# A change to a kernel

A Trainium2 kernel in Tile. Each change is traced through the code before it is run; then its result is given, and at the end why.

## The inputs

From the reference program:

~~~python
kernel_name = 'mk_xattn_ffn_d4_seqx_r8_67eef4'
~~~

The reference program's inputs, by name, type and shape:

~~~text
x: float32 [1, 1024, 128]
ctx_1024: float32 [1, 6404, 128]
mask_BxS2_bk0: bool [1, 6404]
L0_xattn_g1: float32 [128]
L0_xattn_b1: float32 [128]
L0_xattn_g2: float32 [128]
L0_xattn_b2: float32 [128]
L0_xattn_Wq: float32 [128, 1024]
L0_xattn_Wkv: float32 [128, 2048]
L0_xattn_Wout: float32 [1024, 128]
L0_ffn_gate_w: float32 [15, 128]
L0_ffn_fc1_w: float32 [15, 256, 128]
L0_ffn_fc1_b: float32 [15, 256]
L0_ffn_geglu_mult: float32 [15, 128]
L0_ffn_fc2_w: float32 [15, 128, 128]
L0_ffn_fc2_b: float32 [15, 128]
L0_ffn_s_fc1_w: float32 [512, 128]
L0_ffn_s_fc1_b: float32 [512]
L0_ffn_s_geglu_mult: float32 [256]
L0_ffn_s_fc2_w: float32 [128, 256]
L0_ffn_s_fc2_b: float32 [128]
L1_xattn_q_w: float32 [128, 128]
L1_xattn_q_b: float32 [128]
L1_xattn_k_w: float32 [128, 128]
L1_xattn_k_b: float32 [128]
L1_xattn_v_w: float32 [128, 128]
L1_xattn_v_b: float32 [128]
L1_xattn_out_w: float32 [128, 128]
L1_xattn_out_b: float32 [128]
L1_ffn_wr: float32 [128, 8]
L1_ffn_br: float32 [8]
L1_ffn_w1: float32 [8, 128, 512]
L1_ffn_b1: float32 [8, 512]
L1_ffn_w2: float32 [8, 512, 128]
L1_ffn_b2: float32 [8, 128]
L2_xattn_Wq: float32 [128, 128]
L2_xattn_Wk: float32 [128, 128]
L2_xattn_Wv: float32 [128, 128]
L2_xattn_Wo: float32 [128, 128]
L2_ffn_gate_w: float32 [512, 128]
L2_ffn_up_w: float32 [512, 128]
L2_ffn_down_w: float32 [128, 512]
L2_ffn_s_in: float32 [1]
L2_ffn_s_in_down: float32 [1]
L3_xattn_Wq: float32 [128, 128]
L3_xattn_bq: float32 [128]
L3_xattn_Wk: float32 [128, 128]
L3_xattn_bk: float32 [128]
L3_xattn_Wv: float32 [128, 128]
L3_xattn_bv: float32 [128]
L3_ffn_router_w: float32 [128, 8]
L3_ffn_w1: float32 [8, 128, 512]
L3_ffn_b1: float32 [8, 512]
L3_ffn_w2: float32 [8, 512, 128]
L3_ffn_b2: float32 [8, 128]
L3_ffn_gamma: float32 [8, 128]
L3_ffn_beta: float32 [8, 128]
~~~

## The kernel

This version passes the check below. Parts that the changes do not touch are left out, as marked.

~~~python
from contextlib import ExitStack
import numpy as np
import concourse.bass as bass
import concourse.tile as tile
from concourse import bass_isa, mybir
# ... lines 6 to 11 stand in the diff
AF = mybir.ActivationFunctionType
ALU = mybir.AluOpType
AX = mybir.AxisListType
PSUM = bass.MemoryType.PSUM
P = 128
S = 1024
NT = S // P
HALF = 512
D = 128
NC = 6404
NH = 16
# ... lines 23 to 25 left out
class Net:
    def __init__(self, ctx, tc, a, out):
        self.tc, self.nc, self.a, self.out = tc, tc.nc, a, out
        nc = self.nc
# ... lines 30 to 38 stand in the diff
        nc.vector.tensor_copy(self.identb, self.ident)
        self.ones = self.const.tile([P, P], F32, name="ones")
        nc.vector.memset(self.ones, 1.0)
        self.nhalf = self.const.tile([P, NT], F32, name="nhalf")
        nc.vector.memset(self.nhalf, -0.5)
        self.cols = self.const.tile([P, a["cols"].shape[1]], F32, name="cols")
# ... lines 45 to 47 left out
    def col(self, name, i=0, n=1):
        at = COLS[name][0] + i
        return self.cols[:, at : at + n]
    def o_tile(self):
        return self.ps_o.tile([P, 2, HALF], F32, tag="o", name="o_ps")
# ... lines 53 to 59 stand in the diff
        nc.vector.tensor_scalar_add(ve[:rows, :n], var, eps)
        r = self.small.tile([P, NT], F32, tag="rstd", name="rstd")
        nc.gpsimd.tensor_tensor(r[:rows, :n], ve[:rows, :n], self.nhalf[:rows, :n], ALU.pow)
        return r
    def stats(self, src, n, rows=P):
        nc = self.nc
        st = self.small.tile([P, NT, 6], F32, tag="st", name="st")
        mv = self.small.tile([P, NT, 2], F32, tag="mv", name="mv")
        for i in range(n):
            nc.vector.bn_stats(st[:rows, i], src[:rows, i])
            nc.vector.bn_aggr(mv[:rows, i], st[:rows, i])
        return mv
    def layernorm(self, dst, src, n, eps=1e-5, rows=P):
# ... lines 73 to 80 left out
    def transposed(self, src, n, rows=P):
# ... lines 82 to 87 left out
    def normed(self):
        nc = self.nc
        xn = self.xp.tile([P, NT, D], F32, tag="xn", name="xn")
        xnT = self.xp.tile([P, S], F32, tag="xnT", name="xnT")
        self.layernorm(xn, self.x, NT)
        for half in range(2):
            m = self.transposed(xn[:, 4 * half : 4 * half + 4], 4)
            nc.vector.tensor_copy(xnT[:, ts(half, HALF)], m)
        return xn, xnT
    def add_projected(self, attnT, w):
        nc = self.nc
        for half in range(2):
            y = self.m_tile()
            for i in range(4):
                nc.tensor.matmul(
                    y[:, ts(i, P)], attnT[:, ts(4 * half + i, P)], w, start=True, stop=True
                )
            xs = self.x[:, 4 * half : 4 * half + 4, :]
            nc.vector.tensor_tensor(xs, y.rearrange("p (t d) -> p t d", d=D), xs, ALU.add)
    def load_context(self, pool, dst):
        nc, ctxd = self.nc, self.a["ctx"]
        for c0, n in chunks(NC // P * P, 4 * P):
# ... lines 110 to 113 left out
            dst(raw, c0, n // P, P)
        tail = NC % P
        raw = pool.tile([P, 4, D], F32, tag="raw", name="raw")
        nc.sync.dma_start(
            out=raw[:tail, :1], in_=ctxd[NC - tail :].rearrange("(c p) d -> p c d", p=tail)
        )
        dst(raw, NC - tail, 1, tail)
    def attn0(self):
        nc, tc, a = self.nc, self.tc, self.a
        NK = NC + S
        DH = 64
        blocks = chunks(NK, HALF)
# ... lines 126 to 131 stand in the diff
            kTb = big.tile([66, NK], BF16, name="kTb")
            qa = [big.tile([66, S], F32, name=f"qa{i}") for i in range(2)]
            qb = big.tile([66, S], BF16, name="qb")
            v = [big.tile([P, len(keys), DH + 1], F32, name=f"v{i}") for i in range(2)]
            wq = big.tile([P, NH * DH], F32, name="wq0")
            wkv = big.tile([P, 2 * NH * DH], F32, name="wkv0")
            wout = big.tile([P, NH // 2, D], F32, name="wout0")
            nc.scalar.dma_start(out=wq, in_=a["L0_xattn_Wq"])
# ... lines 140 to 148 left out
            with tc.tile_pool(name="a0mask", bufs=2) as mp:
                W = NC // 4
                for at in range(0, NC, W):
                    m8 = mp.tile([1, W], U8, name="m8")
                    nc.sync.dma_start(out=m8, in_=a["mask"][:, at : at + W])
                    bias = mp.tile([1, W], F32, name="bias")
# ... lines 155 to 167 left out
            with tc.tile_pool(name="a0raw", bufs=3) as rawp:
                def normed_keys(raw, c0, n, rows):
                    xn = rawp.tile([P, 4, D], F32, tag="rawn", name="rawn")
                    self.layernorm(xn, raw, n, rows=rows)
                    m = self.transposed(xn, n, rows)
                    nc.scalar.activation(
                        kvT[:, c0 : c0 + n * rows], m[:, : n * rows], AF.Identity,
                        scale=self.col("g1"), bias=self.col("b1"),
                    )
                self.load_context(rawp, normed_keys)
            lat = self.xp.tile([P, NT, D], F32, tag="xn", name="lat")
            self.layernorm(lat, self.x, NT)
            latn = self.xp.tile([P, NT, D], F32, tag="xnT", name="latn")
            self.layernorm(latn, lat, NT)
            for half in range(2):
                m = self.transposed(latn[:, 4 * half : 4 * half + 4], 4)
                nc.scalar.activation(
                    kvT[:, NC + half * HALF : NC + (half + 1) * HALF], m, AF.Identity,
                    scale=self.col("g2"), bias=self.col("b2"),
                )
            pr = st.enter_context(tc.tile_pool(name="a0p", bufs=2))
            def prepare(h):
# ... lines 190 to 207 left out
                for g0, gn in chunks(len(keys), 8):
# ... lines 209 to 216 left out
                    full = gn if keys[g0 + gn - 1][1] == P else gn - 1
# ... lines 218 to 246 left out
            for h in range(NH):
# ... lines 248 to 250 left out
                def values(c, n, pt):
                    for half in range(2):
                        nc.tensor.matmul(
                            o[: DH + 1, half], vh[:n, c, :], pt[:n, half],
                            start=c == 0, stop=c == len(keys) - 1,
                        )
                last = None
                for c, (at, n) in enumerate(keys):
# ... lines 259 to 268 left out
                    last = (c, n, pt)
# ... lines 270 to 274 left out
                ob = pr.tile([DH + 1, 2, HALF], F32, tag="ob", name="ob")
# ... lines 276 to 291 left out
    def ranks_below(self, pool, sc, n, k):
        nc = self.nc
        later = pool.tile([P, n, n], F32, name="later")
# ... lines 295 to 307 left out
        flat = "p t e f -> p (t e f)"
# ... lines 309 to 311 left out
        sel = pool.tile([P, NT, n], F32, name="sel")
# ... lines 313 to 321 left out
    def exp_shifted(self, pool, lg, n, name):
        nc = self.nc
        mx = pool.tile([P, NT], F32, name=name + "mx")
# ... lines 325 to 337 left out
    def weights_transposed(self, pool, cw, n):
        nc = self.nc
        cT = pool.tile([n, S], F32, name="cT")
        for half in range(2):
            m = self.m_tile()
            for i in range(4):
                nc.tensor.transpose(m[:n, ts(i, P)], cw[:, 4 * half + i], self.ident)
            nc.vector.tensor_copy(cT[:, ts(half, HALF)], m[:n])
        return cT
    def add_weighted(self, y, half, cw, e):
        for i in range(4):
            t = 4 * half + i
            self.nc.vector.scalar_tensor_tensor(
                self.x[:, t], y[:, ts(i, P)], cw[:, t, e : e + 1], self.x[:, t], ALU.mult, ALU.add
            )
    def ffn0(self):
# ... lines 354 to 359 stand in the diff
            w1 = wp.tile([P, E, 256], F32, name="w1")
            w2 = wp.tile([P, E, D], F32, name="w2")
            sw1 = wp.tile([P, 512], F32, name="sw1")
# ... lines 363 to 375 left out
            xn, xnT = self.normed()
            sc = self.exp_shifted(wp, self.router(xnT, gw, E), E, "sc")
            self.over_sum(wp, sc, E, "scsum")
            sel = self.ranks_below(wp, sc, E, 3)
# ... lines 380 to 404 left out
            for half in range(2):
# ... lines 406 to 413 left out
                nc.vector.tensor_tensor(xs, y.rearrange("p (t d) -> p t d", d=D), xs, ALU.add)
            for e in range(E):
                act = geglu(
                    w1[:, e, :P], w1[:, e, P:], self.col("L0_b1", 2 * e), self.col("L0_b1", 2 * e + 1)
                )
                for half in range(2):
                    y = self.m_tile()
                    for i in range(4):
                        nc.tensor.matmul(
                            y[:, ts(i, P)], act[:, ts(4 * half + i, P)], w2[:, e],
                            start=True, stop=True,
                        )
# ... lines 426 to 579 stand in the diff
        for k in range(4):
            s = self.s_tile()
            for half in range(2):
                nc.tensor.matmul(
                    s[:, half], w1[:, ts(k, P)], xnT[:, ts(half, HALF)], start=True, stop=True
                )
            nc.scalar.activation(
                h[:, k], s.rearrange("p h q -> p (h q)"), AF.Gelu, bias=self.col(b1, 4 * e + k)
            )
        return h
    def expert_weights(self, wp, L, e):
        w1 = wp.tile([P, 512], F32, tag="w1", name="w1")
        w2 = wp.tile([P, 4, D], F32, tag="w2", name="w2")
        self.nc.sync.dma_start(out=w1, in_=self.a[f"L{L}_ffn_w1"][e])
        self.nc.scalar.dma_start(
            out=w2, in_=self.a[f"L{L}_ffn_w2"][e].rearrange("(k f) d -> f k d", f=P)
        )
        return w1, w2
    def ffn1(self):
# ... lines 599 to 604 stand in the diff
            wr = cp.tile([P, E], F32, name="wr")
            br = cp.tile([P, E], F32, name="br")
            b2 = cp.tile([E, D], F32, name="b2")
            nc.sync.dma_start(out=wr, in_=a["L1_ffn_wr"])
            nc.sync.dma_start(out=br, in_=a["L1_ffn_br"].partition_broadcast(P))
            nc.sync.dma_start(out=b2, in_=a["L1_ffn_b2"])
            xn, xnT = self.normed()
            sc = cp.tile([P, NT, E], F32, name="sc")
            nc.vector.tensor_tensor(
                sc, self.router(xnT, wr, E), br.unsqueeze(1).to_broadcast([P, NT, E]), ALU.add
# ... lines 615 to 618 left out
            for e in range(E):
                w1, w2 = self.expert_weights(wp, 1, e)
                h = self.hidden(hp, xnT, w1, "L1_b1", e)
                for half in range(2):
                    y = self.m_tile()
                    for i in range(4):
                        for k in range(4):
                            nc.tensor.matmul(
                                y[:, ts(i, P)], h[:, k, ts(4 * half + i, P)], w2[:, k],
# ... lines 628 to 630 left out
    def attn_heads(self, ctxT):
        nc, tc, a = self.nc, self.tc, self.a
# ... lines 633 to 638 stand in the diff
            kTb = big.tile([P, NC], BF16, name="kTb")
            qz = big.tile([P, 4, S], F32, name="qz")
            qn = big.tile([P, 4, S], BF16, name="qn")
            vz = [big.tile([P, 4 * 136], F32, name=f"vz{i}") for i in range(2)]
            wq = big.tile([P, 4, P], F32, name="wq")
            wk = big.tile([P, D], F32, name="wk")
            wv = big.tile([P, D], F32, name="wv")
            wo = big.tile([P, D], F32, name="wo")
            for t, name in ((wq, "wq"), (wk, "wk"), (wv, "wv"), (wo, "wo")):
# ... lines 648 to 650 left out
            xn, xnT = self.normed()
# ... lines 652 to 666 left out
            def rows(i):
                g = i % 4
                return i // 4, g, slice(32 * g, 32 * g + 32)
# ... lines 670 to 696 left out
            def least(step, low):
                n = step[2]
                mneg = pr.tile([P, HALF], BF16, tag="mneg", name="mneg")
# ... lines 700 to 716 left out
            def make_values(c, at, n):
                z = vz[c % 2]
                m = self.m_tile()
                nc.tensor.matmul(m[:n, :D], ctxT[:, at : at + n], wv, start=True, stop=True)
                dst = z.rearrange("p (j x) -> p j x", x=136)[:n, :, :P]
                dst = dst.rearrange("p j (g y) -> p j g y", y=32)[:, :, :, :8]
                src = m[:n, :D].rearrange("p (g j d) -> p j g d", g=4, j=4)
                for j in range(4):
                    nc.vector.tensor_copy(dst[:, j], src[:, j])
            def values(step, e):
                c, at, n, half = step
                if half == 0:
                    make_values(c, at, n)
                z = vz[c % 2]
                for i in range(NH):
                    j, g, r = rows(i)
                    nc.tensor.matmul(
                        o[r, half], z[:n, ds(P * j + 32 * g, 32)], e[:n, i],
                        start=c == 0 and j == 0, stop=c == len(keys) - 1 and j == 3,
                    )
            def new_low():
                return pr.tile([P, 2, HALF], F32, tag="low", name="low")
# ... lines 739 to 741 left out
            mneg = least(steps[0], low)
            done = None
            for i, step in enumerate(steps):
# ... lines 745 to 751 left out
                if after:
                    mneg = least(after, low)
# ... lines 754 to 758 left out
            ob = pr.tile([P, 2, HALF], F32, tag="ob", name="ob", bufs=1)
# ... lines 760 to 764 left out
        nc.vector.tensor_reduce(m, w, AX.X, ALU.max, apply_absolute_value=True)
# ... lines 766 to 774 left out
    def quantize(self, qp, w, n, gs, igs):
# ... lines 776 to 781 left out
        nc.vector.tensor_reduce(sc, wb, AX.X, ALU.max, apply_absolute_value=True)
# ... lines 783 to 793 left out
        big = [qp.tile([P, S], F32, tag=f"q{i}", name=f"q{i}")[:, :n] for i in range(2)]
# ... lines 795 to 804 left out
        nc.vector.scalar_tensor_tensor(t, mag, 2.5, t, ALU.is_ge, ALU.add)
        nc.vector.tensor_scalar_mul(t, t, 2.0)
        for mid in (1.75, 1.25, 0.75, 0.25):
            nc.vector.scalar_tensor_tensor(t, mag, mid, t, ALU.is_ge, ALU.add)
        nc.vector.tensor_scalar_mul(dq, dq, 0.5)
        tb = t.rearrange("p (b s) -> p b s", s=16)
        nc.vector.tensor_tensor(tb, tb, dq.unsqueeze(2).to_broadcast([P, nb, 16]), ALU.mult)
# ... lines 812 to 814 left out
        )
    def ffn2(self):
# ... lines 817 to 822 stand in the diff
            sin = sp.tile([P, 2], F32, name="sin")
            nc.sync.dma_start(out=sin[:, 0:1], in_=a["L2_ffn_s_in"].partition_broadcast(P))
            nc.sync.dma_start(out=sin[:, 1:2], in_=a["L2_ffn_s_in_down"].partition_broadcast(P))
# ... lines 826 to 838 left out
            for name, w in raw.items():
                flat = w.rearrange("p k d -> p (k d)")
                gs = self.global_scale(sp, flat, name + "m")
                self.quantize(qp, flat, FF, gs, self.inverse(sp, gs, name + "i"))
                wT[name] = sp.tile([P, FF], F32, name=name + "T")
                nc.vector.tensor_copy(wT[name], self.transposed(w, 4))
            xn = self.xp.tile([P, NT, D], F32, tag="xn", name="xn")
            self.layernorm(xn, self.x, NT)
            self.quantize(qp, xn.rearrange("p t d -> p (t d)"), S, sin[:, 0:1], isin[:, 0:1])
            xqT = self.xp.tile([P, S], F32, tag="xnT", name="xqT")
# ... lines 849 to 851 left out
            for t2 in range(NT // 2):
# ... lines 853 to 864 left out
                for i in range(2):
                    t = 2 * t2 + i
                    hT = hp.tile([P, FF], F32, tag="hT", name="hT")
                    nc.scalar.copy(
                        hT, self.transposed(h[:, i].rearrange("p (k d) -> p k d", d=P), 4)
                    )
                    y = self.m_tile()
                    for k in range(4):
                        nc.tensor.matmul(
                            y[:, :D], hT[:, ts(k, P)], wT["down"][:, ts(k, P)],
                            start=k == 0, stop=k == 3,
                        )
                    nc.vector.tensor_tensor(self.x[:, t], y[:, :D], self.x[:, t], ALU.add)
    def ffn3(self):
# ... lines 879 to 884 stand in the diff
            wr = cp.tile([P, E], F32, name="wr")
            b2 = cp.tile([1, E, D], F32, name="b2")
# ... lines 887 to 891 left out
            nc.scalar.dma_start(out=gam, in_=a["L3_ffn_gamma"].partition_broadcast(P))
            xn, xnT = self.normed()
            lg = cp.tile([P, NT, E], F32, name="lg")
            nc.vector.tensor_copy(lg, self.router(xnT, wr, E))
            sel = self.ranks_below(cp, lg, E, 2)
# ... lines 897 to 901 left out
            for e in range(E):
# ... lines 903 to 905 left out
                for half in range(2):
# ... lines 907 to 914 left out
                    tt = slice(4 * half, 4 * half + 4)
# ... lines 916 to 927 left out
                nc.vector.tensor_tensor(
                    res, res, gam[:, e : e + 1].to_broadcast([P, NT, D]), ALU.mult
                )
                nc.vector.tensor_tensor(self.x, self.x, res, ALU.add)
    def run(self, stages):
# ... lines 933 to 936 left out
            self.ffn0()
        with ExitStack() as st:
# ... lines 939 to 945 stand in the diff
                    self.load_context(rawp, keep)
            if 2 in stages:
                self.attn_softmax(ctxT, 1, a["L1_bo"])
            if 3 in stages:
                self.ffn1()
            if 4 in stages:
                self.attn_heads(ctxT)
            if 5 in stages:
                self.ffn2()
            if 6 in stages:
                self.attn_softmax(ctxT, 3)
        if 7 in stages:
            self.ffn3()
        nc.sync.dma_start(out=self.out.rearrange("(t p) d -> p t d", p=P), in_=self.x)
# ... lines 960 to 967 stand in the diff
        "L0_b1": i["L0_ffn_fc1_b"].reshape(30, P).T,
# ... lines 969 to 979 stand in the diff
    for name, p in parts.items():
# ... lines 981 to 1002 stand in the diff
    for h in range(NH):
        out[:, 8 * h : 8 * h + 8, h % 4] = w[8 * h : 8 * h + 8].T
# ... lines 1005 to 1021 stand in the diff
        "L0_gateT": i["L0_ffn_gate_w"].T,
        "L0_w1T": i["L0_ffn_fc1_w"].transpose(2, 0, 1),
# ... lines 1024 to 1036 stand in the diff
        "L0_xattn_Wq", "L0_xattn_Wkv", "L0_xattn_Wout", "L1_ffn_wr", "L1_ffn_br", "L1_ffn_w1",
        "L1_ffn_w2", "L1_ffn_b2", "L2_ffn_gate_w", "L2_ffn_up_w", "L2_ffn_down_w", "L2_ffn_s_in",
        "L2_ffn_s_in_down", "L3_ffn_router_w", "L3_ffn_w1", "L3_ffn_w2", "L3_ffn_b2",
# ... lines 1040 to 1042 left out
    return {k: np.ascontiguousarray(v) for k, v in out.items()}
def program(nc, ins, stages=frozenset(range(8))):
    aps = {
        k: nc.dram_tensor(f"in_{k}", v.shape, mybir.dt.from_np(v.dtype), kind="ExternalInput").ap()
# ... lines 1047 to 1059 left out
~~~

## The check

Each version is built for the chip and then run in the instruction-level simulator with its race detector on. The run must end, and the outputs must be finite and agree with the reference within bounds. A version can fail by a data race, a semaphore race, a deadlock, NaN or inf, wrong values, a read of memory that it has not written, or a refusal by the build. The simulator fills memory that was never written with NaN and refuses most reads of bytes that still belong to an earlier tile. Tile gives a tile its slot at its first write; tiles of one tag take their slots in the order in which the code first writes them, while other ready work may be reordered; a deadlock over slots is found when the kernel is built.

## Change 1, to the kernel above

~~~diff
--- before.py
+++ after.py
@@ -6,6 +6,7 @@
 from concourse.bass import ds, ts
 from concourse.masks import make_identity
 F32 = mybir.dt.float32
+F32R = mybir.dt.float32r
 BF16 = mybir.dt.bfloat16
 I32 = mybir.dt.int32
 U8 = mybir.dt.uint8
@@ -30,9 +31,7 @@
         self.const = ctx.enter_context(tc.tile_pool(name="const", bufs=1))
         self.small = ctx.enter_context(tc.tile_pool(name="small", bufs=3))
         self.xp = ctx.enter_context(tc.tile_pool(name="xp", bufs=1))
-        self.ps_o = ctx.enter_context(tc.tile_pool(name="ps_o", bufs=1, space=PSUM))
-        self.ps_s = ctx.enter_context(tc.tile_pool(name="ps_s", bufs=2, space=PSUM))
-        self.ps_m = ctx.enter_context(tc.tile_pool(name="ps_m", bufs=2, space=PSUM))
+        self.ps_o = self.ps_s = self.ps_m = self.ps_pair = None
         self.ident = self.const.tile([P, P], F32, name="ident")
         make_identity(nc, self.ident)
         self.identb = self.const.tile([P, P], BF16, name="identb")
@@ -53,7 +52,17 @@
     def s_tile(self):
         return self.ps_s.tile([P, 2, HALF], F32, tag="s", name="s_ps")
     def m_tile(self):
+        if self.ps_pair is not None:
+            return self.pair_tile()[:, 0]
         return self.ps_m.tile([P, HALF], F32, tag="m", name="m_ps")
+    def pair_tile(self):
+        return self.ps_pair.tile([P, 2, HALF], F32, tag="pair", name="pair_ps")
+    def common_banks(self, st):
+        tc = self.tc
+        self.ps_pair = None
+        self.ps_o = st.enter_context(tc.tile_pool(name="ps_o", bufs=1, space=PSUM))
+        self.ps_s = st.enter_context(tc.tile_pool(name="ps_s", bufs=2, space=PSUM))
+        self.ps_m = st.enter_context(tc.tile_pool(name="ps_m", bufs=2, space=PSUM))
     def rstd(self, var, eps, n, rows=P):
         nc = self.nc
         ve = self.small.tile([P, NT], F32, tag="ve", name="ve")
@@ -126,6 +135,7 @@
         keys = chunks(NK, P)
         NB = len(blocks)
         with ExitStack() as st:
+            self.common_banks(st)
             big = st.enter_context(tc.tile_pool(name="a0big", bufs=1))
             kvT = big.tile([P, NK], F32, name="kvT")
             kT = [big.tile([66, NK], F32, name=f"kT{i}") for i in range(2)]
@@ -354,6 +364,7 @@
         nc, tc, a = self.nc, self.tc, self.a
         E = 15
         with ExitStack() as st:
+            self.common_banks(st)
             wp = st.enter_context(tc.tile_pool(name="f0w", bufs=1))
             hp = st.enter_context(tc.tile_pool(name="f0h", bufs=2))
             gw = wp.tile([P, E], F32, name="gw")
@@ -426,154 +437,310 @@
                     self.add_weighted(y, half, cw, e)
     def attn_softmax(self, ctxT, L, bo=None):
         nc, tc, a = self.nc, self.tc, self.a
+        ET = mybir.EngineType
         blocks = chunks(NC, HALF)
         keys = chunks(NC, P)
-        NB = len(blocks)
+        NB, NK = len(blocks), len(keys)
+        NKP = NK * P
+        PAIRS = NH // 2
         VW = 9
+        KR = 33
         scale = 8.0**-0.5
         with ExitStack() as st:
+            self.ps_pair = st.enter_context(tc.tile_pool(name=f"a{L}ps_m", bufs=2, space=PSUM))
+            ps_x = st.enter_context(tc.tile_pool(name=f"a{L}ps_x", bufs=1, space=PSUM))
+            ps_y = st.enter_context(tc.tile_pool(name=f"a{L}ps_y", bufs=1, space=PSUM))
+            ps_o = st.enter_context(tc.tile_pool(name=f"a{L}ps_o", bufs=1, space=PSUM))
+            dram = st.enter_context(
+                tc.tile_pool(name=f"a{L}dram", bufs=1, space=bass.MemoryType.DRAM)
+            )
             big = st.enter_context(tc.tile_pool(name=f"a{L}big", bufs=1))
             pr = st.enter_context(tc.tile_pool(name=f"a{L}p", bufs=2))
-            kT = [big.tile([P, NC], F32, name=f"kT{i}") for i in range(2)]
-            v = big.tile([P, len(keys), NH * VW + 32], F32, name="v")
-            wq = big.tile([P, 4, P], F32, name="wq")
-            wk = big.tile([P, 2, P], F32, name="wk")
-            wv = big.tile([P, D], F32, name="wv")
-            wo = big.tile([P, 4, D], F32, name="wo")
-            bv = big.tile([P, D], F32, name="bv")
-            sel = big.tile([P, P], F32, name="selr")
-            for t, name in ((wq, "wq"), (wk, "wk"), (wv, "wv"), (wo, "wo")):
+            kd = dram.tile([2, P, NC], F32, name="kd")
+            kbd = dram.tile([P, NC], BF16, name="kbd")
+            kS = [big.tile([P, NKP], F32R, name=f"kS{i}") for i in range(2)]
+            qS = [big.tile([P, S], F32R, name=f"qS{i}") for i in range(2)]
+            kb = big.tile([P, NC], BF16, name="kb")
+            qb = big.tile([P, S], BF16, name="qb")
+            v = big.tile([P, NK, NH * VW + 24], F32, name="v")
+            qhl = big.tile([P, 2, S], F32R, name="qhl")
+            qbf = big.tile([P, S], BF16, name="qbf")
+            mneg = big.tile([P, NT, P], F32, name="mneg")
+            wq = big.tile([P, P], F32, name="wq")
+            wk = big.tile([P, P], F32, name="wk")
+            wv = big.tile([P, P], F32, name="wv")
+            won = big.tile([P, D], F32, name="won")
+            wo = big.tile([P, PAIRS, D], F32, name="wo")
+            sel = big.tile([4, P], F32, name="selr")
+            bqs = big.tile([P, 1], F32, name="bqs")
+            for t, name in ((wq, "wq"), (wk, "wk"), (wv, "wv"), (won, "won"), (wo, "wo")):
                 nc.sync.dma_start(out=t, in_=a[f"L{L}_{name}"])
             nc.sync.dma_start(out=sel, in_=a["den_rows"])
-            nc.scalar.dma_start(out=bv, in_=a[f"L{L}_bv"].partition_broadcast(P))
+            bot = big.tile([P, D], F32, name="bot")
             if bo is not None:
-                bot = big.tile([P, D], F32, name="bot")
-                nc.scalar.dma_start(out=bot, in_=bo.partition_broadcast(P))
-            xn, xnT = self.normed()
-            if bo is not None:
-                nc.vector.tensor_tensor(
-                    self.x, self.x, bot.unsqueeze(1).to_broadcast([P, NT, D]), ALU.add
-                )
+                nc.sync.dma_start(out=bot, in_=bo.partition_broadcast(P))
+            for t in kS:
+                nc.gpsimd.memset(t[:, NC:].bitcast(F32), 0.0)
+                for g in range(2):
+                    r = 64 * g + 32
+                    nc.gpsimd.memset(t[r : r + 1, :NC].bitcast(F32), 1.0)
+            for t in qS:
+                nc.gpsimd.memset(t.bitcast(F32), 0.0)
+            nc.gpsimd.memset(mneg, 0.0)
             nc.gpsimd.memset(v[:, :, NH * VW :], 1.0)
             v4 = v[:, :, : NH * VW].rearrange("p c (h w) -> p c h w", w=VW)
-            for h in range(NH):
-                nc.gpsimd.memset(v4[:, :, h, 8:9], 1.0)
-            mneg = [big.tile([P, NT, P], F32, name=f"mneg{i}") for i in range(2)]
-            for t in mneg:
-                nc.gpsimd.memset(t, 0.0)
-            def make_keys(t, kTb):
-                for at, n in blocks:
-                    m = self.m_tile()
+            nc.gpsimd.memset(v4[:, :, :, 8], 1.0)
+            st.enter_context(
+                tc.manual_schedule(engines={ET.PE, ET.Activation, ET.DVE})
+            )
+            bvr = pr.tile([P, P], F32, name="bvr", bufs=1)
+            nc.vector.tensor_scalar_mul(bvr, self.ones, self.col(f"L{L}_bv"))
+            nc.vector.tensor_scalar_mul(bqs, self.col(f"L{L}_bq"), scale)
+            xn, xnT = self.normed()
+            cb = self.m_tile()
+            nc.tensor.matmul(cb[:, :D], bvr, won, start=True, stop=True)
+            if bo is None:
+                nc.vector.tensor_copy(bot, cb[:, :D])
+            else:
+                nc.vector.tensor_tensor(bot, cb[:, :D], bot, ALU.add)
+            nc.vector.tensor_tensor(
+                self.x, self.x, bot.unsqueeze(1).to_broadcast([P, NT, D]), ALU.add
+            )
+            m = self.pair_tile()
+            for half in range(2):
+                nc.tensor.matmul(
+                    m[:, half], wq, xnT[:, ts(half, HALF)], start=True, stop=True
+                )
+            q32 = pr.tile([P, S], F32, name="q32", bufs=1)
+            nc.scalar.activation(
+                q32, m.rearrange("p h q -> p (h q)"), AF.Identity, scale=scale, bias=bqs
+            )
+            nc.vector.tensor_copy(qbf, q32)
+            nc.vector.tensor_copy(qhl[:, 0], q32)
+            nc.vector.tensor_tensor(qhl[:, 1], q32, qhl[:, 0].bitcast(F32), ALU.subtract)
+            def rows(p, g):
+                h = 2 * p + g
+                r = 64 * g + 32 * (p % 2)
+                return slice(8 * h, 8 * h + 8), slice(r, r + 8)
+            def load_q(p):
+                for g in range(2):
+                    f, r = rows(p, g)
+                    nc.sync.dma_start(out=qb[r], in_=qbf[f])
+            def load_kb(p):
+                for g in range(2):
+                    f, r = rows(p, g)
+                    nc.sync.dma_start(out=kb[r], in_=kbd[f])
+            def load_parts(p):
+                for g in range(2):
+                    f, _ = rows(p, g)
+                    r = 64 * g + 32
+                    nc.gpsimd.memset(qS[p % 2][r : r + 1].bitcast(F32), 0.0)
+                    for i in range(4):
+                        r = 64 * g + 8 * i
+                        nc.sync.dma_start(
+                            out=qS[p % 2][r : r + 8].bitcast(F32), in_=qhl[f, i % 2].bitcast(F32)
+                        )
+                        nc.sync.dma_start(
+                            out=kS[p % 2][r : r + 8, :NC].bitcast(F32), in_=kd[i // 2, f]
+                        )
+            for p in range(2):
+                load_q(p)
+            mxs = {}
+            def max_group(p, i):
+                if i == 0:
+                    mxs[p] = self.small.tile([P, NT, NB, 2], F32, tag="mx", name="mx", bufs=2)
+                b, t = divmod(i, NT)
+                at, n = blocks[b]
+                m = self.pair_tile()
+                for g in range(2):
+                    _, r = rows(p, g)
                     nc.tensor.matmul(
-                        m[:, :n], wk[:, t], ctxT[:, at : at + n], start=True, stop=True
-                    )
-                    nc.vector.tensor_scalar_add(
-                        kT[t][:, at : at + n], m[:, :n], self.col(f"L{L}_bk", t)
-                    )
-                    nc.gpsimd.tensor_copy(kTb[:, at : at + n], kT[t][:, at : at + n])
-                    yield
-            def make_values():
-                for c, (at, n) in enumerate(keys):
-                    m = self.m_tile()
-                    nc.tensor.matmul(m[:n, :D], ctxT[:, at : at + n], wv, start=True, stop=True)
-                    nc.vector.tensor_tensor(
-                        v4[:n, c, :, :8], m[:n, :D].rearrange("p (h d) -> p h d", d=8),
-                        bv[:n].rearrange("p (h d) -> p h d", d=8), ALU.add,
-                    )
-                    yield
-            qz, kTbs = {}, {}
-            def prepare(u):
-                t = u // 2
-                if u % 2 == 0:
-                    kTbs[t] = pr.tile([P, NC], BF16, tag="kTb", name="kTb", bufs=1)
-                    yield from make_keys(t, kTbs[t])
-                kTb = kTbs[t]
-                q = pr.tile([P, S], F32, tag="qz", name="qz")
-                qb = pr.tile([P, S], BF16, tag="qb", name="qb")
-                for half in range(2):
-                    m = self.m_tile()
+                        m[:, g, :n], qb[r, ts(t, P)], kb[r, at : at + n], start=True, stop=True
+                    )
+                nc.vector.tensor_reduce(mxs[p][:, t, b], m[:, :, :n], AX.X, ALU.max)
+            def max_found(p):
+                nc.vector.tensor_reduce(
+                    mneg.rearrange("p t (g r) -> p t g r", r=64)[:, :, :, 32],
+                    mxs.pop(p).rearrange("p t b g -> p t g b"), AX.X, ALU.max, negate=True,
+                )
+            def max_to_rows(p):
+                m = self.pair_tile()
+                for t in range(NT):
+                    nc.tensor.transpose(m[:, t // 4, ts(t % 4, P)], mneg[:, t], self.ident)
+                q = qS[p % 2]
+                nc.vector.tensor_tensor(
+                    q, m.rearrange("p h q -> p (h q)"), q.bitcast(F32), ALU.add
+                )
+            for b0 in range(0, NB, 2):
+                some = blocks[b0 : b0 + 2]
+                at = some[0][0]
+                n = sum(w for _, w in some)
+                s = ps_x.tile([P, 2, HALF], F32, tag="x", name="x_ps")
+                flat = s.rearrange("p h q -> p (h q)")
+                for j, (c0, w) in enumerate(some):
                     nc.tensor.matmul(
-                        m, wq[:, u], xnT[:, ts(half, HALF)], start=True, stop=True
-                    )
-                    nc.vector.tensor_scalar(
-                        q[:, ts(half, HALF)], m, self.col(f"L{L}_bq", u), scale, ALU.add, ALU.mult
-                    )
-                    nc.gpsimd.tensor_copy(qb[:, ts(half, HALF)], q[:, ts(half, HALF)])
-                    yield
-                mx = self.small.tile([P, NT, 4, NB], F32, tag="mx", name="mx", bufs=2)
-                for tt in range(NT):
-                    for i, (at, n) in enumerate(blocks):
-                        for g in range(4):
-                            r = slice(32 * g, 32 * g + 32)
-                            m = self.m_tile()
-                            nc.tensor.matmul(
-                                m[:, :n], qb[r, ts(tt, P)], kTb[r, at : at + n],
-                                start=True, stop=True,
-                            )
-                            nc.vector.tensor_reduce(
-                                mx[:, tt, g, i : i + 1], m[:, :n], AX.X, ALU.max
-                            )
-                            yield
-                mn = mneg[u % 2]
-                nc.vector.tensor_reduce(
-                    mn.rearrange("p t (g r) -> p t g r", r=32)[:, :, :, 16], mx, AX.X, ALU.max,
-                    negate=True,
+                        s[:, j, :w], wk, ctxT[:, c0 : c0 + w], start=True, stop=True
+                    )
+                bk = self.col(f"L{L}_bk")
+                kbc = pr.tile([P, 2 * HALF], BF16, tag="kbc", name="kbc")
+                nc.scalar.activation(kbc[:, :n], flat[:, :n], AF.Identity, bias=bk)
+                for p in range(2):
+                    for g in range(2):
+                        f, r = rows(p, g)
+                        nc.sync.dma_start(out=kb[r, at : at + n], in_=kbc[f, :n])
+                nc.sync.dma_start(out=kbd[:, at : at + n], in_=kbc[:, :n])
+                k32 = pr.tile([P, 2 * HALF], F32, tag="px", name="k32", bufs=3)
+                nc.scalar.activation(k32[:, :n], flat[:, :n], AF.Identity, bias=bk)
+                kh = pr.tile([P, 2 * HALF], F32, tag="px", name="kh", bufs=3)
+                nc.gpsimd.tensor_copy(kh[:, :n].bitcast(F32R), k32[:, :n])
+                nc.gpsimd.tensor_tensor(k32[:, :n], k32[:, :n], kh[:, :n], ALU.subtract)
+                nc.sync.dma_start(out=kd[0, :, at : at + n], in_=kh[:, :n])
+                nc.sync.dma_start(out=kd[1, :, at : at + n], in_=k32[:, :n])
+                for i in range(b0 * NT, (b0 + len(some)) * NT):
+                    max_group(0, i)
+            for p in range(2):
+                load_parts(p)
+            max_found(0)
+            for c0 in range(0, NK, 8):
+                some = keys[c0 : c0 + 8]
+                s = ps_x.tile([P, 2, HALF], F32, tag="x", name="x_ps")
+                sv = s.rearrange("p b (c d) -> p (b c) d", d=D)
+                for j, (at, n) in enumerate(some):
+                    nc.tensor.matmul(
+                        sv[:n, j], ctxT[:, at : at + n], wv, start=True, stop=True
+                    )
+                full = sum(n == P for _, n in some)
+                for j0, j1, n in ((0, full, P), (full, len(some), some[-1][1])):
+                    if j0 < j1:
+                        nc.scalar.copy(
+                            v4[:n, c0 + j0 : c0 + j1, :, :8],
+                            sv[:n, j0:j1].rearrange("p c (h d) -> p c h d", d=8),
+                        )
+            max_to_rows(0)
+            per_pair = NB * NT
+            ahead = 8
+            made = [per_pair]
+            later = {}
+            def more_max():
+                p, i = divmod(made[0], per_pair)
+                if p >= PAIRS:
+                    return
+                max_group(p, i)
+                made[0] += 1
+                if i == per_pair - 1:
+                    max_found(p)
+                    later.setdefault(step + 2, []).append(lambda: max_to_rows(p))
+                    if p + 2 < PAIRS:
+                        load_q(p + 2)
+                        load_kb(p + 2)
+            def values(p, c, o, pts):
+                n = keys[c][1]
+                for j in range(4):
+                    h = 2 * p + j % 2
+                    nc.tensor.matmul(
+                        o[32 * j : 32 * j + 32], v[:n, c, ds(VW * h, 32)], pts[j][:n],
+                        start=c == 0, stop=c == NK - 1,
+                    )
+            def out_of_banks(o):
+                ob = pr.tile([P, HALF], F32, tag="ob", name="ob")
+                nc.scalar.copy(ob, o)
+                dr = pr.tile([P, 16], F32, tag="dr", name="dr")
+                dd = dram.tile([4, HALF], F32, tag="dd", name="dd", bufs=2)
+                nc.sync.dma_start(
+                    out=dd, in_=ob.rearrange("(j r) n -> j r n", r=32)[:, 8]
                 )
-                for half in range(2):
-                    m = self.m_tile()
-                    for i in range(4):
-                        nc.tensor.transpose(m[:, ts(i, P)], mn[:, 4 * half + i], self.ident)
-                    qs = q[:, ts(half, HALF)]
-                    nc.vector.tensor_tensor(qs, m, qs, ALU.add)
-                    yield
-                qz[u] = q
-            for _ in prepare(0):
-                pass
-            for _ in make_values():
-                pass
-            for u in range(4):
-                ahead = prepare(u + 1) if u < 3 else iter(())
-                q, k = qz[u], kT[u // 2]
-                o = self.o_tile()
-                def values(c, n, half, pts):
-                    for g in range(4):
-                        h = 4 * u + g
+                nc.sync.dma_start(out=dr, in_=dd.rearrange("j (a e) -> (j a) e", e=16))
+                return ob, dr
+            def inverted(dr):
+                nc.vector.reciprocal(dr, dr)
+                rr = pr.tile([4, HALF], F32, tag="rr", name="rr")
+                rd = dram.tile([4, HALF], F32, tag="rd", name="rd", bufs=2)
+                nc.sync.dma_start(out=rd.rearrange("j (a e) -> (j a) e", e=16), in_=dr)
+                nc.sync.dma_start(out=rr, in_=rd)
+                return rr
+            def normalized(ob, rr):
+                m = self.m_tile()
+                nc.tensor.matmul(m, sel, rr, start=True, stop=True)
+                nc.vector.tensor_tensor(ob, m, ob, ALU.mult)
+            def projected(p, ob):
+                y = self.pair_tile()
+                for i in range(4):
+                    for half in range(2):
+                        r = slice(64 * half, 64 * half + 64)
                         nc.tensor.matmul(
-                            o[32 * g : 32 * g + 32, half], v[:n, c, ds(VW * h, 32)],
-                            pts[g // 2][:n, g % 2], start=c == 0, stop=c == len(keys) - 1,
+                            y[:, half, ts(i, P)], ob[r, ts(i, P)], wo[r, p],
+                            start=True, stop=True,
                         )
-                last = None
-                for c, (at, n) in enumerate(keys):
-                    for half in range(2):
-                        ss = [self.s_tile() for _ in range(2)]
-                        for g in range(4):
-                            r = slice(32 * g, 32 * g + 32)
-                            nc.tensor.matmul(
-                                ss[g // 2][:n, g % 2], k[r, at : at + n], q[r, ts(half, HALF)],
-                                start=True, stop=True,
-                            )
-                        pts = []
-                        for s in ss:
-                            pt = pr.tile([P, 2, HALF], F32, tag="p", name="pt", bufs=4)
+                x = self.x.rearrange("p t d -> p (t d)")
+                nc.vector.tensor_tensor(x, y.rearrange("p h q -> p (h q)"), x, ALU.add)
+            def finish(p, o, at):
+                got = {}
+                def first():
+                    got["ob"], got["dr"] = out_of_banks(o)
+                def second():
+                    got["rr"] = inverted(got["dr"])
+                def third():
+                    normalized(got["ob"], got["rr"])
+                def fourth():
+                    projected(p, got["ob"])
+                first()
+                for i, f in ((3, second), (6, third), (7, fourth)):
+                    later.setdefault(at + i, []).append(f)
+                if p + 2 < PAIRS:
+                    later.setdefault(at + 5, []).append(lambda: load_parts(p + 2))
+            order = ("SMSMSP", "SMSMP", "SMSMSP")
+            step = 0
+            waiting = []
+            accs = {}
+            for _ in range(ahead):
+                more_max()
+            tiles = []
+            for p in range(PAIRS):
+                accs[p] = None
+                pending = [(c, j) for c in range(NK) for j in range(4)]
+                place = {}
+                for c in range(NK):
+                    for what in order[c % 3]:
+                        if what == "M":
+                            if made[0] < per_pair + ahead + (step + 1) * per_pair / NK:
+                                more_max()
+                        elif what == "S":
+                            two = (len(place) % 3) == 0
+                            some = [pending.pop(0) for _ in range(2 if two else 1)]
+                            n = keys[some[0][0]][1]
+                            if two:
+                                s = ps_x.tile([P, 2, HALF], F32, tag="x", name="x_ps")
+                                pt = pr.tile([P, 2, HALF], F32, tag="px", name="px", bufs=3)
+                            else:
+                                s = ps_y.tile([P, 1, HALF], F32, tag="y", name="y_ps")
+                                pt = pr.tile([P, 1, HALF], F32, tag="py", name="py", bufs=3)
+                            for i, (c1, j) in enumerate(some):
+                                half, g = divmod(j, 2)
+                                r = slice(64 * g, 64 * g + KR)
+                                nc.tensor.matmul(
+                                    s[:, i], kS[p % 2][r, ts(c1, P)],
+                                    qS[p % 2][r, ts(half, HALF)], start=True, stop=True,
+                                )
+                                place[c1, j] = pt[:, i]
                             nc.scalar.activation(pt[:n], s[:n], AF.Exp)
-                            pts.append(pt)
-                        if last:
-                            values(*last)
-                        last = (c, n, half, pts)
-                        for _ in range(5):
-                            next(ahead, None)
-                values(*last)
-                for _ in ahead:
-                    pass
-                ob = pr.tile([P, 2, HALF], F32, tag="ob", name="ob", bufs=1)
-                nc.vector.tensor_copy(ob, o)
-                rc = pr.tile([P, 2, HALF], F32, tag="rc", name="rc", bufs=1)
-                for half in range(2):
-                    m = self.m_tile()
-                    nc.tensor.matmul(m, sel, ob[:, half], start=True, stop=True)
-                    nc.vector.reciprocal(rc[:, half], m)
-                nc.vector.tensor_tensor(ob, ob, rc, ALU.mult)
-                self.add_projected(ob.rearrange("p h q -> p (h q)"), wo[:, u])
+                        elif waiting:
+                            pp, cc, pts = waiting.pop(0)
+                            if accs[pp] is None:
+                                accs[pp] = ps_o.tile([P, HALF], F32, tag="o", name="o_ps")
+                            values(pp, cc, accs[pp], pts)
+                            if cc == NK - 1:
+                                finish(pp, accs[pp], step)
+                    waiting.append((p, c, [place[c, j] for j in range(4)]))
+                    for f in later.pop(step, ()):
+                        f()
+                    step += 1
+            pp, cc, pts = waiting.pop(0)
+            values(pp, cc, accs[pp], pts)
+            finish(pp, accs[pp], step)
+            for at in sorted(later):
+                for f in later[at]:
+                    f()
+        self.ps_pair = None
     def hidden(self, hp, xnT, w1, b1, e):
         nc = self.nc
         h = hp.tile([P, 4, S], F32, tag="h", name="h")
@@ -599,6 +766,7 @@
         nc, tc, a = self.nc, self.tc, self.a
         E = 8
         with ExitStack() as st:
+            self.common_banks(st)
             cp = st.enter_context(tc.tile_pool(name="f1c", bufs=1))
             wp = st.enter_context(tc.tile_pool(name="f1w", bufs=3))
             hp = st.enter_context(tc.tile_pool(name="f1h", bufs=2))
@@ -633,6 +801,7 @@
         keys = chunks(NC, P)
         scale = 8.0**-0.5
         with ExitStack() as st:
+            self.common_banks(st)
             big = st.enter_context(tc.tile_pool(name="a2big", bufs=1))
             pr = st.enter_context(tc.tile_pool(name="a2p", bufs=2))
             kT = big.tile([P, NC], F32, name="kT")
@@ -817,6 +986,7 @@
         nc, tc, a = self.nc, self.tc, self.a
         FF = 512
         with ExitStack() as st:
+            self.common_banks(st)
             sp = st.enter_context(tc.tile_pool(name="f2s", bufs=1))
             qp = st.enter_context(tc.tile_pool(name="f2q", bufs=2))
             hp = st.enter_context(tc.tile_pool(name="f2h", bufs=2))
@@ -879,6 +1049,7 @@
         nc, tc, a = self.nc, self.tc, self.a
         E = 8
         with ExitStack() as st:
+            self.common_banks(st)
             cp = st.enter_context(tc.tile_pool(name="f3c", bufs=1))
             wp = st.enter_context(tc.tile_pool(name="f3w", bufs=3))
             hp = st.enter_context(tc.tile_pool(name="f3h", bufs=2))
@@ -939,7 +1110,8 @@
             cp = st.enter_context(tc.tile_pool(name="ctxp", bufs=1))
             if stages & {2, 4, 6}:
                 ctxT = cp.tile([P, NC], F32, name="ctxT")
-                with tc.tile_pool(name="ctxraw", bufs=3) as rawp:
+                with tc.tile_pool(name="ctxraw", bufs=3) as rawp, ExitStack() as banks:
+                    self.common_banks(banks)
                     def keep(raw, c0, n, rows):
                         m = self.transposed(raw, n, rows)
                         nc.scalar.copy(ctxT[:, c0 : c0 + n * rows], m[:, : n * rows])
@@ -960,8 +1132,6 @@
 COLS = {}
 def _columns(inputs):
     i = inputs
-    k_ones = np.zeros((P, 2), np.float32)
-    k_ones[16::32] = 1.0
     parts = {
         "g1": i["L0_xattn_g1"][:, None], "b1": i["L0_xattn_b1"][:, None],
         "g2": i["L0_xattn_g2"][:, None], "b2": i["L0_xattn_b2"][:, None],
@@ -969,11 +1139,11 @@
         "L0_mult": i["L0_ffn_geglu_mult"].T,
         "L0_sb1": i["L0_ffn_s_fc1_b"].reshape(4, P).T,
         "L0_smult": i["L0_ffn_s_geglu_mult"].reshape(2, P).T,
-        "L1_bq": _by_four(i["L1_xattn_q_b"][:, None])[0],
-        "L1_bk": np.where(k_ones > 0, k_ones, _by_two(i["L1_xattn_k_b"][:, None])[0]),
+        "L1_bq": i["L1_xattn_q_b"][:, None], "L1_bk": i["L1_xattn_k_b"][:, None],
+        "L1_bv": i["L1_xattn_v_b"][:, None],
         "L1_b1": i["L1_ffn_b1"].reshape(32, P).T,
-        "L3_bq": _by_four(i["L3_xattn_bq"][:, None])[0],
-        "L3_bk": np.where(k_ones > 0, k_ones, _by_two(i["L3_xattn_bk"][:, None])[0]),
+        "L3_bq": i["L3_xattn_bq"][:, None], "L3_bk": i["L3_xattn_bk"][:, None],
+        "L3_bv": i["L3_xattn_bv"][:, None],
         "L3_b1": i["L3_ffn_b1"].reshape(32, P).T,
     }
     at = 0
@@ -981,22 +1151,6 @@
         COLS[name] = (at, p.shape[1])
         at += p.shape[1]
     return np.concatenate(list(parts.values()), 1)
-def _by_four(w):
-    w = np.asarray(w)
-    out = np.zeros((w.shape[1], P, 4), w.dtype)
-    for h in range(NH):
-        u, g = divmod(h, 4)
-        r = 32 * g + 8 * (u % 2)
-        out[:, r : r + 8, u] = w[8 * h : 8 * h + 8].T
-    return out
-def _by_two(w):
-    w = np.asarray(w)
-    out = np.zeros((w.shape[1], P, 2), w.dtype)
-    for h in range(NH):
-        u, g = divmod(h, 4)
-        r = 32 * g + 8 * (u % 2)
-        out[:, r : r + 8, u // 2] = w[8 * h : 8 * h + 8].T
-    return out
 def _by_group(w):
     w = np.asarray(w)
     out = np.zeros((w.shape[1], P, 4), w.dtype)
@@ -1005,17 +1159,17 @@
     return out
 def _out_rows(w):
     w = np.asarray(w)
-    out = np.zeros((P, 4, w.shape[1]), w.dtype)
+    out = np.zeros((P, NH // 2, w.shape[1]), w.dtype)
     for h in range(NH):
-        u, g = divmod(h, 4)
-        out[32 * g : 32 * g + 8, u] = w[8 * h : 8 * h + 8]
+        p, g = divmod(h, 2)
+        for half in range(2):
+            r = 64 * half + 32 * g
+            out[r : r + 8, p] = w[8 * h : 8 * h + 8]
     return out
 def arrays(inputs):
     i = {k: np.asarray(v) for k, v in inputs.items()}
     parts = lambda w: np.ascontiguousarray(w.transpose(0, 2, 1))
-    den = np.zeros((P, P), np.float32)
-    for g in range(4):
-        den[32 * g + 8, 32 * g : 32 * g + 32] = 1.0
+    den = np.repeat(np.eye(4, dtype=np.float32), 32, axis=1)
     out = {
         "x": i["x"][0], "ctx": i["ctx_1024"][0], "mask": i["mask_BxS2_bk0"],
         "cols": _columns(i), "den_rows": den,
@@ -1024,13 +1178,13 @@
         "L0_w2T": i["L0_ffn_fc2_w"].transpose(2, 0, 1),
         "L0_s1T": i["L0_ffn_s_fc1_w"].T, "L0_s2T": i["L0_ffn_s_fc2_w"].T,
         "L0_b2": np.concatenate([i["L0_ffn_fc2_b"], i["L0_ffn_s_fc2_b"][None]]),
-        "L1_wq": parts(_by_four(i["L1_xattn_q_w"])), "L1_wk": parts(_by_two(i["L1_xattn_k_w"])),
-        "L1_wv": i["L1_xattn_v_w"].T, "L1_bv": i["L1_xattn_v_b"],
+        "L1_wq": i["L1_xattn_q_w"].T, "L1_wk": i["L1_xattn_k_w"].T,
+        "L1_wv": i["L1_xattn_v_w"].T, "L1_won": i["L1_xattn_out_w"].T,
         "L1_wo": _out_rows(i["L1_xattn_out_w"].T), "L1_bo": i["L1_xattn_out_b"],
         "L2_wq": parts(_by_group(i["L2_xattn_Wq"])), "L2_wk": i["L2_xattn_Wk"].T,
         "L2_wv": i["L2_xattn_Wv"].T, "L2_wo": i["L2_xattn_Wo"].T,
-        "L3_wq": parts(_by_four(i["L3_xattn_Wq"])), "L3_wk": parts(_by_two(i["L3_xattn_Wk"])),
-        "L3_wv": i["L3_xattn_Wv"].T, "L3_bv": i["L3_xattn_bv"],
+        "L3_wq": i["L3_xattn_Wq"].T, "L3_wk": i["L3_xattn_Wk"].T,
+        "L3_wv": i["L3_xattn_Wv"].T, "L3_won": np.eye(P, dtype=np.float32),
         "L3_wo": _out_rows(np.eye(P, dtype=np.float32)),
     }
     for name in (
~~~

### Trace

1. The hunks in order.
 - An `F32R` name is added.
 - The global PSUM pools become per-stage `common_banks`. `m_tile` returns half of a pair tile inside `attn_softmax`.
 - `attn_softmax` is rewritten: new PSUM pools, DRAM tiles `kd`, `kbd`, `dd`, `rd`, split `kS`/`qS`, a manual order on PE, ACT and DVE, and head pairs instead of fours.
 - `common_banks` is called in every other stage and for the context load.
 - The host arrays lose `_by_four`/`_by_two`, move `L*_bv` into `cols`, gain `L*_won`, reshape `wo`, and make `den_rows` `[4, 128]`.

2. PSUM. `pair` takes 2 x 2 banks, `ps_x` 2, `ps_y` 1 and `ps_o` 1, so 8. `common_banks` takes 2 + 4 + 2 = 8. The context load closes its banks before `attn_softmax` opens its own. Banks fit.

3. SBUF is near the limit.
 - `big`: `kS` 52224, `qS` 8192, `kb` 12808, `qb` 2048, `v` 51*168*4 = 34272, `qhl` 8192, `qbf` 2048, `mneg` 4096, four weights 2048, `wo` 4096, `sel`, `bot` and `bqs` about 1060. Sum about 131084.
 - `pr`: `bvr` 512, `q32` 4096, `kbc` 4096, `px` 12288, `py` 6144, `ob` 4096, `rr` 4096, `dr` 128. Sum 35456.
 - `ctxT` is 25616, `xp` 8192, const and small about 9700.
 - The total is about 210050 against about 208 KiB. Some lines of the small pools are left out; the printed ones fit.

4. Do different row tiles write one bank? In `max_group`, `g` chooses both row tile and bank `m[:, g]`. In the scores, a two-score tile puts its two `j` in two banks, and the one-score tile is alone. In `projected`, `half` selects rows and bank together. The Trainium skill's page on PSUM forbids two row tiles in one bank at once, and none of these does that. `values` writes four quadrants of one bank, whose zero regions are separate. This closes.

5. Uninitialized bytes. `v[:n, c, ds(135, 32)]` ends at 167, inside 168. Columns 144.. and column 8 of each head's nine are memset. `kS[:, NC:]` is zero and rows 32 and 96 are one, so the 128-column stationary of chunk 50 is written. `pts[j][:n]` uses n = 4 there, and Exp writes `pt[:4]`. The one-score and two-score tiles give 5, 8 and 12 scores after steps 0, 1 and 2, so `place[c, j]` exists at each append.

6. Slots under manual order. Three `px` tiles serve steps 0 and 1. The fourth, in step 2, reuses the first, last read by `values` of chunk 0 at the end of step 1. The fourth `py` in step 2 reuses one released there too. In step 3, `values` of chunk 1 is already issued. No cycle shows.

7. Precision and layout. Query parts are high, low, high, low; key parts high, high, low, low; so all four products are summed over rows 64g to 64g+31. Row 64g+32 carries the shift from `mneg`, written at columns 32 and 96. Low parts read as F32R lose only tiny bits. DMA views are bitcast to equal dtypes, so no cast. The bias fold `bv @ won` is added once to `x`, which is algebraically right.

8. Who writes `qb`/`kb` for pair 2? The start does `for p in range(2): load_q(p)`, and the key loop fills `kb` for pairs 0 and 1. Later loads are in `more_max`, at the end of pair p, for p + 2. But `made = [per_pair]` begins at pair 1, so the first such call loads pair 3. Pair 0's maxima were done outside `more_max`, and nothing loads pair 2. Pair 2's maxima come from pair 0's rows. The bytes are written, so no NaN. The shift is constant over keys, so by itself softmax cancels it unless exp overflows or underflows.

9. Is the shift row always in `qS` before a pair's scores? `NB` = 13, `NT` = 8, so `per_pair` = 104. `NK` = 51, and each string in `order` has two M, so one pair's scores issue at most 102 maxima. The eight ahead give made = 112 at step 0. The cap `112 + (step + 1) * 2.039` never binds, so after step s made = 112 + 2(s + 1).
 - Pair 1: 208 is reached in step 47, `max_to_rows` runs at step 49, scores begin at 51. In time.
 - Pair 2: 312 in step 99, rows at the end of 101, scores at 102. In time by the last step.
 - Pair 3: 416 needs s = 151, rows registered for 153. Pair 3's scores begin at step 153, and `later.pop(step, ())` runs after that step's body.

10. Following pair 3. `load_parts(3)` ran at step 102 + 5 = 107 and set row 64g+32 of `qS[1]` to zero. Step 153 issues three S tiles, five scores: chunk 0 with all four j, and chunk 1 with j = 0. They read a zero shift and give exp(s). Then `max_to_rows(3)` adds the shift, and all later chunks give exp(s - max). Program order on PE and DVE fixes this, with the write after the read tracked, so it is no race.

11. Later pairs. Pair 4 completes in step 203, rows at 205, start 204. Pair 5: step 255, rows 257, start 255. Pair 6: 307, 309, start 306. Pair 7: 359, 361, start 357. Each mixes several unshifted chunks with shifted ones in one accumulator, numerator and denominator alike. The first chunks are overweighted by exp(max).

12. Size of the effect. Inputs and weight scales are not printed. With scores of order one over 6404 keys the maximum is near 4, so 128 keys get about 50 times their weight and dominate. With very small scores exp(max) is near 1 and both this and step 8 vanish in tolerance. With scores above 88 the unshifted exp would overflow instead.

13. Denominator path. `ob` rows 8, 40, 72 and 104 hold sums; they go through `dd`, `dr`, reciprocal, `rd`, `rr`, and `sel` spreads row j over 32 partitions. DRAM tiles have writers before readers. `finish` registers its work up to step + 7, and the tail runs the rest in order. No fault.

14. Forecast. The late shift of pairs 3 to 7 is certain on every schedule and finite for ordinary scores, in both layers 1 and 3. It should surface as a disagreement with the reference. The doubt left is whether the scores are small enough to hide it.

Verdict before the run: it gives wrong values (chance of passing: 38 in 100).

### Result

The version produced NaN or inf.

~~~text
NonfiniteError: dt.float32@x_ps_43369_set:[[1024, 128], [1, 1024]]_acted has 24606 nonfinite elements, 18.77288818359375%
~~~

## Trying a fix

Steps 8 to 11 found unloaded pair 2 rows and late shifts; step 12 named overflow. `x_ps_43369`, 128 by 1024, fits a two-score tile under `AF.Exp`: 24606 of 131072 elements is 18.77 percent. Which bad shift struck first is not shown; both need mending.

~~~diff
--- before.py
+++ after.py
@@ -602,4 +602,6 @@
                 load_parts(p)
             max_found(0)
+            load_q(2)
+            load_kb(2)
             for c0 in range(0, NK, 8):
                 some = keys[c0 : c0 + 8]
@@ -689,5 +691,5 @@
                 if p + 2 < PAIRS:
                     later.setdefault(at + 5, []).append(lambda: load_parts(p + 2))
-            order = ("SMSMSP", "SMSMP", "SMSMSP")
+            order = ("SMSMSP", "SMSMP", "SMSMSMP")
             step = 0
             waiting = []
~~~

Pair 2 now gets its own rows. A third M every third step lets the cap govern: pair p's maxima end at step 51p - 5 and its shift enters at 51p - 3, before step 51p and after `load_parts`. No tile is added, so space stays equal. The extra `pair` slots are released by their reductions. The chief risks are a fault hidden behind the overflow, such as F32R accuracy with large scores, or a race in the DRAM exchanges. Chance of passing: 77 in 100.

The patched version passed the check.

The run confirms the two edits together: the build, the race detector and the comparison with the reference all pass. No run separated the missing loads from the late shift, and the patched version was not run on a chip. The patch cures the faults in the program itself. It gives up no overlap and no part of the change; the guard leaves most of the added M turns unused.

## Why change 1 failed

All keys of a pair must be scored with the same shift, so it must be in place before the pair's first score, and it must keep Exp in range. The rule comes from the code's softmax: a shift cancels only if it is constant over the keys and Exp neither overflows nor underflows to a zero sum. This kernel meets it with the maximum over the pair's own rows. Before the change, `prepare(u + 1)` made its own query rows and its own shift, and `for _ in ahead: pass` drained it before the next unit.

A chip would be harmed too, since it would execute the same program order and arithmetic (not run).

The trace in hindsight. Steps 8 to 11 reached both faults, and their step counts hold on a recount. The error is in how step 12 weighed its cases and in the forecast of step 14. Step 12 took "scores of order one" as its first case, though it said rightly that no scale was printed and that scores above 88 would overflow. Its word "dominate" is also too strong for three of pair 3's four `j`: 128 keys at 50 times their weight count as 6400, against 6276 for the other keys, so they are about half of the sum. Step 14 then forecast finite results "for ordinary scores".

Step 8 named overflow for pair 2 and left it unweighed.

The printed code gave a hint. It spends 104 matmul groups per pair, `max_found` and `max_to_rows` on nothing but a shift that cancels mathematically. That machinery matters only where unshifted Exp may leave its range, so its failure pointed to inf before wrong values. The message names an intermediate result, so a nonfinite value is reported before any comparison of outputs.

Step 3 came within 5 KiB of the limit using rounded const and small pools. The patched version keeps the same allocations, so space was not the fault.

To carry over. When a change pipelines the softmax maximum ahead of the scores, count the groups issued per pair against those needed and check who loads each pair's rows. If the shift is late or taken from another pair, weigh overflow in Exp before wrong values.
